# A change to a kernel

A Trainium2 kernel in raw Bass. Each change is traced through the code before it is run; then its result is given, and at the end why.

## The inputs

From the reference program:

~~~python
kernel_name = 'mk_conv_preact_d2_conv_nchw256_49dd4a'
_drawn_inputs = setup_inputs
def setup_inputs(seed: int = 0):
    np.random.seed(seed)
    _w = jnp.asarray
    def _rec_inputs():
        import jax
        import jax.numpy as jnp
        _gk = jax.random.key(seed)
        x = -0.0002023 + 1 * jax.random.normal(jax.random.fold_in(_gk, 1), (8, 256, 56, 56), jnp.float32)
        return x
    x = _rec_inputs()
    def _L0_conv_setup():
        import jax, jax.numpy as jnp
        import numpy as np
        KH, KW = (3, 3)
        PAD = 1
        STRIDE = 1
        IN_CH, OUT_CH = (256, 256)
        SPARSITY = 0.9
        key = jax.random.key(seed)
        kx, kw, km = jax.random.split(key, 3)
        x = jax.random.normal(kx, (8, IN_CH, 56, 56), dtype=jnp.float32)
        in_feats = IN_CH * KH * KW
        w_dense = jax.random.normal(kw, (OUT_CH, in_feats), dtype=jnp.float32) * 0.05
        mask = (jax.random.uniform(km, (OUT_CH, in_feats)) > SPARSITY).astype(jnp.float32)
        weight = w_dense * mask
        return {'x': x, 'weight': weight}
    _L0_conv_all = _L0_conv_setup()
    _L0_conv_in = {k: v for k, v in _L0_conv_all.items() if k in ('weight', )}
    del _L0_conv_all
    def _L1_conv_setup():
        import jax, jax.numpy as jnp
        from jax import lax
        import numpy as np
        WS = 4
        DIM = 8
        HEADS = 32
        TOT = 256
        CIN = 256
        COUT = 256
        NS = 1
        BN_EPS = 1e-05
        def _avg_pool5(x):
            s = lax.reduce_window(x, 0.0, lax.add, (1, 1, 5, 5), (1, 1, 1, 1), [(0, 0), (0, 0), (2, 2), (2, 2)])
            return s / 25.0
        key = jax.random.key(seed)
        k0, k1, k2 = jax.random.split(key, 3)
        B, H, W = (4, 192, 192)
        x = jax.random.normal(k0, (B, CIN, H, W), jnp.float32)
        qkv_w = jax.random.normal(k1, (3 * TOT, CIN), jnp.float32) * 0.02
        proj_w = jax.random.normal(k2, (COUT, TOT * (1 + NS)), jnp.float32) * 0.02
        bn_gamma = jnp.ones((COUT,), jnp.float32)
        bn_beta = jnp.zeros((COUT,), jnp.float32)
        bn_mean = jnp.zeros((COUT,), jnp.float32)
        bn_var = jnp.ones((COUT,), jnp.float32)
        return {'x': x, 'qkv_w': qkv_w, 'proj_w': proj_w, 'bn_gamma': bn_gamma, 'bn_beta': bn_beta, 'bn_mean': bn_mean, 'bn_var': bn_var}
    _L1_conv_all = _L1_conv_setup()
    _L1_conv_in = {k: v for k, v in _L1_conv_all.items() if k in ('qkv_w', 'proj_w', 'bn_gamma', 'bn_beta', 'bn_mean', 'bn_var', )}
    del _L1_conv_all
    return {
        "x": x,
        "L0_conv_weight": _L0_conv_in["weight"],
        "L1_conv_qkv_w": _L1_conv_in["qkv_w"],
        "L1_conv_proj_w": _L1_conv_in["proj_w"],
        "L1_conv_bn_gamma": _L1_conv_in["bn_gamma"],
        "L1_conv_bn_beta": _L1_conv_in["bn_beta"],
        "L1_conv_bn_mean": _L1_conv_in["bn_mean"],
        "L1_conv_bn_var": _L1_conv_in["bn_var"],
    }
def setup_inputs(seed=0):
    import zlib
    import numpy as np
    out = dict(_drawn_inputs(seed))
    spreads = {'L1_conv_bn_gamma': (1.0, 0.6),
     'L1_conv_bn_beta': (0.0, 0.1),
     'L1_conv_bn_mean': (0.0, 0.1),
     'L1_conv_bn_var': (1.0, 0.6)}
    factors = {}
    for name, (base, spread) in spreads.items():
        noise = np.random.default_rng([zlib.crc32(name.encode()), seed]).standard_normal(out[name].shape)
        drawn = base * np.exp(spread * noise) if base else spread * noise
        out[name] = jnp.asarray(drawn.astype(out[name].dtype))
    for name, factor in factors.items():
        out[name] = (out[name] * factor).astype(out[name].dtype)
    return out
~~~

## The kernel

This version passes the check below. Parts that the changes do not touch are left out, as marked.

~~~python
import numpy as np
import concourse.bass as bass
from concourse import mybir
from contextlib import ExitStack
F32 = mybir.dt.float32
F32R = mybir.dt.float32r
ALU = mybir.AluOpType
ACT = mybir.ActivationFunctionType
AXIS = mybir.AxisListType
B, C, H, W = 8, 256, 56, 56
P = 128
KT = C // P
MT = C // P
HW = H * W
TAPS = 3
PADW = W + 2
PRODUCTS = (1, 2, 0, 3)
PARTS = ((0, 0), (0, 1), (1, 0))
PAIRS = W // 2
CONV_H = 14
CONV_CHUNKS = H // CONV_H
CONV_IN = CONV_H + 2
CONV_N = CONV_H * PAIRS
CONV_D = KT * CONV_IN * PAIRS
CONV_STEPS = CONV_CHUNKS * len(PRODUCTS)
XP_STEPS = 2 * CONV_CHUNKS - 1
TAPS_K = KT * TAPS * C
WS = 4
TOK = WS * WS
WIN_PER_ROW = W // WS
ROWS = H // WS
ROW_TOK = WIN_PER_ROW * TOK
NWIN = 8
TT = NWIN * TOK
WINDOWS = ROWS * WIN_PER_ROW
TILES = -(-WINDOWS // NWIN)
RING = 4 * TT
CHUNKS = 7
CHUNK = HW // CHUNKS
DIM = 8
G = 2 * C // P
QUADS = P // 32
HEADS_Q = 32 // DIM
QW = HEADS_Q * (DIM + 1)
HEADS_B = G * HEADS_Q
SLOTS = NWIN + 1
GN_GROUP = C // 32
GN_EPS = 1e-5
BN_EPS = 1e-5
DEN_EPS = 1e-15
POOL_SCALE = 1.0 / 25.0
HEAD_ROWS = ROWS - 2
HEAD = HEAD_ROWS * ROW_TOK
DMA = 16
WARM_GROUP_NORM, WARM_FIRST_ROW, WARM_START = 4, 16, 22
CONSTS = 10
BANK_Q = 0
BANK_KV = 1
BANK_O = 2
BANK_A = 4
BANK_G, GCOL = 4, 500
BANK_IDLE = 1
BANK_C = ((4, 5), (6, 7))
def tile_units(t):
    return 2 if (t + 1) * NWIN <= WINDOWS else 1
def tiles_from(row):
    return sum(1 for t in range(TILES) if min((t * NWIN + NWIN - 1) // WIN_PER_ROW, ROWS - 1) == row)
def parts_of_row(row, size):
    first, end = row * WIN_PER_ROW, (row + 1) * WIN_PER_ROW
    while first < end:
        stop = min(end, (first // size + 1) * size)
        yield first, stop - first
        first = stop
def parts_of_tile(t):
    first, end = t * NWIN, min((t + 1) * NWIN, WINDOWS)
    while first < end:
        row, col = divmod(first, WIN_PER_ROW)
        n = min(end - first, WIN_PER_ROW - col)
        yield row, col, n, first - t * NWIN
        first += n
NORM_AT = {r: r * WIN_PER_ROW // NWIN - 3 for r in range(ROWS)}
STATS_AT = {1 + 3 * c: c for c in range(CHUNKS)}
LOOPED = TILES - 3
GN_AT = TILES - 2
def rows_at(table, j):
    return [r for r, at in table.items() if at == j]
def build(nc, x, w_conv, w_q, w_kv, w_proj, bn, gavg, pool_m, ident, hmask, vinit, out):
    ctx = ExitStack()
    with ctx:
        def sb(name, shape, dtype=F32):
            return ctx.enter_context(nc.sbuf_tensor(name, shape, dtype))
        def sem(name):
            return ctx.enter_context(nc.semaphore(name))
        wc = sb("wc", [P, 2, 4, KT * TAPS, C], F32R)
        wq = sb("wq", [P, 2, KT, C], F32R)
        wkv = sb("wkv", [P, 2, KT, 2 * C], F32R)
        wp = sb("wp", [P, QUADS, C])
        bnp = sb("bnp", [P, 4, MT])
        gav = sb("gav", [P, P])
        poolm = sb("poolm", [TT, TT], F32R)
        idn = sb("idn", [P, P])
        hm = sb("hm", [P, HEADS_Q])
        hm4 = sb("hm4", [P, 4 * QW])
        vwin = sb("vwin", [TT, NWIN])
        vmask = sb("vmask", [TT, 2])
# ... lines 106 to 114 left out
        dev = sb("dev", [P, 8, KT])
        gn0 = sb("gn0", [P, 2, KT])
        gn1 = sb("gn1", [P, 2, KT])
        bni = sb("bni", [P, MT])
# ... lines 119 to 137 left out
        ps = ctx.enter_context(nc.psum_tensor("ps", [P, 8, 512], F32))
# ... lines 139 to 150 left out
        w_loaded = sem("w_loaded")
# ... lines 152 to 156 left out
        gsum_done = sem("gsum_done")
# ... lines 158 to 165 left out
        v_ready = sem("v_ready")
        vp_ready = sem("vp_ready")
        q_ready = sem("q_ready")
        qraw_ready = sem("qraw_ready")
        at_ready = sem("at_ready")
        y_ready = sem("y_ready")
# ... lines 172 to 185 left out
        gn_var = sem("gn_var")
# ... lines 187 to 194 left out
        masked = sem("masked")
# ... lines 196 to 203 left out
        def xs_row(par, mt, row, n=ROW_TOK):
            return xs[:, bass.ds(par, 1), mt, bass.ds(row * ROW_TOK, n)]
        def held(eng, value):
            return value if isinstance(value, int) else eng.to_reg(value)
        def alone(eng, value):
            value = held(eng, value)
            eng.wait_ge(w_loaded, DMA)
            return value
        @block.sync
        def _(sp):
            def load_x(img, part):
                lo, hi, loaded = ((0, HEAD, x_loaded), (HEAD, HW, x_tail_loaded))[part]
                for kt in range(KT):
                    sp.dma_start(xs[:, bass.ds(img % 2, 1), kt, lo:hi],
                                 x[bass.ds(img, 1), kt * P:(kt + 1) * P, lo:hi].rearrange("o p n -> p o n")).then_inc(loaded, DMA)
            def store_row(b, row):
                t = ((row + 1) * WIN_PER_ROW - 1) // NWIN
                sp.wait_ge(out_ready, alone(sp, b * TILES + t + 1))
                for mt in range(MT):
                    sp.dma_start(out[bass.ds(b, 1), mt * P:(mt + 1) * P, row * ROW_TOK:(row + 1) * ROW_TOK]
                                 .rearrange("o p n -> p o n"),
                                 xs_row(b % 2, mt, row)).then_inc(stored, DMA)
            sp.dma_start(bnp[:], bn).then_inc(bn_loaded, DMA)
            sp.dma_start(wspace[:, 0:TAPS * TAPS_K], w_conv).then_inc(w_loaded, DMA)
            sp.dma_start(gav[:], gavg).then_inc(gav_loaded, DMA)
            load_x(0, 0)
            load_x(0, 1)
            for dst, src in ((wq_raw, w_q), (wkv_raw, w_kv), (poolm_raw, pool_m), (idn[:], ident), (hm[:], hmask),
                             (vwin[:], vinit[:, NWIN, 0, 0:NWIN])):
                sp.dma_start(dst, src).then_inc(c_loaded, DMA)
            for g in range(G):
                sp.dma_start(wp[32 * g:32 * g + 32], w_proj[:, g, :].rearrange("(q i) o -> i q o", q=QUADS)).then_inc(c_loaded, DMA)
            sp.wait_ge(c_loaded, CONSTS * DMA)
            sp.wait_ge(x_loaded, KT * DMA)
            sp.wait_ge(x_tail_loaded, KT * DMA)
            sp.wait_ge(w_ready, len(PRODUCTS))
            load_x(1, 0)
            load_x(1, 1)
            with sp.Fori(0, B - 2) as b:
                for row in range(HEAD_ROWS):
                    store_row(b, row)
                sp.wait_ge(stored, alone(sp, (b * ROWS + HEAD_ROWS) * (MT * DMA)))
                load_x(b + 2, 0)
                for row in range(HEAD_ROWS, ROWS):
                    store_row(b, row)
                sp.wait_ge(stored, alone(sp, (b + 1) * (MT * ROWS * DMA)))
                load_x(b + 2, 1)
            for b in (B - 2, B - 1):
                for row in range(ROWS):
                    store_row(b, row)
            sp.wait_ge(stored, B * MT * ROWS * DMA)
        @block.tensor
        def _(pe):
            def keep_warm(n, bank=BANK_IDLE):
                for _ in range(n):
                    nc.tensor.matmul(ps[:, bank, :], wkv[:, 0, 0, 0:P], wkv[:, 0, 0, :], start=True, stop=True)
            def conv(img, first=False):
                with pe.Fori(0, CONV_CHUNKS) as c:
                    for kk, k in enumerate(PRODUCTS):
# ... lines 263 to 266 left out
                        for mt in range(MT):
# ... lines 268 to 279 left out
                            last.then_inc(conv_done, 1)
            def group_sums(n, steps=(0, 1)):
                for s in steps:
                    if s == 1 and len(steps) == 2:
                        keep_warm(WARM_GROUP_NORM)
                    pe.wait_ge(gn_in, 2 * n + s + 1)
                    src = mv[:, :, 0] if s == 0 else dev[:, 1, :]
                    nc.tensor.matmul(ps[:, BANK_G, GCOL + s * KT:GCOL + (s + 1) * KT], gav[:], src,
                                     start=True, stop=True).then_inc(gsum_done, 1)
            def keys_values(n, e):
                pe.wait_ge(xh_low, n)
                for i, (part_w, part_x) in enumerate(PARTS):
                    for kt in range(KT):
                        last = nc.tensor.matmul(ps[0:TT, BANK_KV, :], xt[:, part_x, e, kt, :], wkv[:, part_w, kt, :],
                                                start=(i == 0 and kt == 0), stop=(i == len(PARTS) - 1 and kt == KT - 1))
                last.then_inc(kv_done, 1)
            def q_of_tile(e):
                for mt in range(MT):
                    for i, (part_w, part_x) in enumerate(PARTS):
                        for kt in range(KT):
                            last = nc.tensor.matmul(ps[:, BANK_Q, mt * TT:(mt + 1) * TT],
                                                    wq[:, part_w, kt, mt * P:(mt + 1) * P], xt[:, part_x, e, kt, :],
                                                    start=(i == 0 and kt == 0), stop=(i == len(PARTS) - 1 and kt == KT - 1))
                last.then_inc(q_done, 1)
            def pooled(n):
                pe.wait_ge(kv_low, n)
                for part in range(2):
                    last = nc.tensor.matmul(ps[0:TT, BANK_KV, :], poolm[:], kv_part[:, part, :],
                                            start=(part == 0), stop=(part == 1))
                last.then_inc(pool_done, 1)
            def keys_times_values(h, e, units):
                for gg in range(2):
                    for r in range(2 * units):
                        for q in range(QUADS):
                            k0 = h * C + gg * P + 32 * q
                            v0 = (gg * QUADS + q) * QW
                            last = nc.tensor.matmul(
                                ps[32 * q:32 * q + 32, BANK_A + r, (h * 2 + gg) * 2 * QW:(h * 2 + gg + 1) * 2 * QW],
                                kr[32 * r:32 * r + 32, e, k0:k0 + 32],
                                ve[32 * r:32 * r + 32, e, :, h, v0:v0 + QW], start=True, stop=True)
                if h == 1:
                    last.then_inc(ktv_done, 1)
            def attend(e, units):
                for u in range(units):
                    for g in range(G):
                        for r in range(2):
                            for c in range(4):
                                w = 4 * u + c
                                k0 = ((g % 2) * 2 + w % 2) * QW
                                last = nc.tensor.matmul(
                                    ps[32 * c:32 * c + 32, BANK_O + r, (u * G + g) * QW:(u * G + g + 1) * QW],
                                    qs[64 * r:64 * r + 64, g, e, w * 32:w * 32 + 32],
                                    kvm[64 * r:64 * r + 64, g // 2, w // 2, k0:k0 + QW],
                                    start=True, stop=True)
                last.then_inc(att_done, 1)
            def project(e, units):
                n = units * TT // 2
                for mt in range(MT):
                    for q in range(QUADS):
                        last = nc.tensor.matmul(ps[:, BANK_Q, mt * TT:mt * TT + n],
                                                wp[:, q, mt * P:(mt + 1) * P], at[:, q, e, 0:n],
                                                start=(q == 0), stop=(q == QUADS - 1))
                last.then_inc(proj_done, 1)
            def turn(n, units):
                pe.wait_ge(ao_ready, n)
                for r in range(2):
                    for u in range(units):
                        last = nc.tensor.transpose(ps[:, BANK_O + r, u * P:(u + 1) * P],
                                                   ao[:, (2 * r + u) * P:(2 * r + u + 1) * P], idn[:])
                    last.then_inc(tr_done, 1)
            def tile(b, T, e, s=None, sums=None):
                first, final = s == 0, s == TILES - 1
                units = 1 if final else 2
                n0, n1, n2 = held(pe, T), held(pe, T + 1), held(pe, T + 2)
                pe.wait_ge(w_loaded, DMA)
                pe.wait_ge(v_ready, n1)
                if not first:
                    pe.wait_ge(masked, n0)
                keys_times_values(0, e, units)
                pe.wait_ge(w_loaded, DMA)
                pe.wait_ge(vp_ready, n1)
                keys_times_values(1, e, units)
                if sums is not None:
                    group_sums(sums, (0,))
                if not final:
                    pe.wait_ge(xh_low, n2)
                    pe.wait_ge(q_ready, n1)
                    if not first:
                        pe.wait_ge(y_ready, n0)
                    q_of_tile(1 - e)
                    keys_values(n2, 1 - e)
                pe.wait_ge(w_loaded, DMA)
                pe.wait_ge(masked, n1)
                pe.wait_ge(q_ready, n1)
                pe.wait_ge(qp_ready, n1)
                if not first:
                    pe.wait_ge(at_ready, n0)
                attend(e, units)
                if sums is not None:
                    group_sums(sums, (1,))
                if not first and not final:
                    pe.wait_ge(at_ready, n0)
                    pe.wait_ge(q_ready, n2)
                    project(1 - e, 2)
                if not final:
                    pooled(n2)
                turn(n1, units)
            def attention(b, last_image):
                t0 = held(pe, b * TILES + 1)
                pe.wait_ge(xh_low, t0)
                q_of_tile(0)
                keys_values(t0, 0)
                pooled(t0)
                tile(b, b * TILES, 0, 0)
                with pe.Fori(0, LOOPED // 2) as i:
                    for e in (1, 0):
                        tile(b, b * TILES + i * 2 + (2 - e), e)
                for s in range(LOOPED + 1, TILES):
                    tile(b, b * TILES + s, s % 2, s, 2 * b + 2 if s == GN_AT and not last_image else None)
            def last_tiles(b):
                for t in (TILES - 2, TILES - 1):
                    pe.wait_ge(at_ready, b * TILES + t + 1)
                    pe.wait_ge(y_ready, b * TILES + t + 1)
                    project(t % 2, tile_units(t))
            pe.wait_ge(gav_loaded, DMA)
            group_sums(0, (0,))
            group_sums(0, (1,))
            for _ in range(WARM_START):
                nc.tensor.matmul(ps[:, BANK_IDLE, 0:P], gav[:], gav[:], start=True, stop=True)
            conv(0, first=True)
            group_sums(1)
            pe.wait_ge(att_w_low, 2)
            pe.wait_ge(c_loaded, CONSTS * DMA)
            with pe.Fori(0, B - 1) as b:
                attention(b, False)
                conv(b + 1)
                last_tiles(b)
                group_sums(2 * b + 3)
                keep_warm(WARM_FIRST_ROW)
                pe.wait_ge(y_ready, (b + 1) * TILES + 1)
            attention(B - 1, True)
            last_tiles(B - 1)
        @block.scalar
        def _(act):
            def root(n):
                act.wait_ge(gn_var, n + 1)
                nc.scalar.activation(dev[:, 3, :], dev[:, 2, :], ACT.Sqrt).then_inc(root_ready, 1)
            def split(v, kk, first=False):
                act.wait_ge(d_ready, v + 1)
                if not first:
                    act.wait_ge(conv_done, 2 * v - 2)
                nc.scalar.copy(dp[:, kk % 2, 0, :], dt[:, kk % 2, :]).then_inc(d_high, 1)
            def split_rest(img):
                with act.Fori(0, CONV_CHUNKS - 1) as c:
                    for kk in range(4):
                        split(img * CONV_STEPS + c * 4 + 2 + kk, kk)
                for kk in (2, 3):
                    split(img * CONV_STEPS + CONV_STEPS - 4 + kk, kk)
            def split_tile(b, t):
                act.wait_ge(xh_ready, b * TILES + t + 1)
                if t >= 2:
                    act.wait_ge(kv_done, b * TILES + t - 1)
                o = t * TT % RING
                nc.scalar.copy(xt[:, 0, t % 2], xh[:, :, o:o + TT]).then_inc(xh_high, 1)
            def keys_values(b, t):
                act.wait_ge(kv_done, b * TILES + t + 1)
                if t >= 1:
                    act.wait_ge(pool_done, b * TILES + t)
                nc.scalar.copy(kv_part[:, 0, :], ps[0:TT, BANK_KV, :])
                if t >= 2:
                    act.wait_ge(ktv_done, b * TILES + t - 1)
                nc.scalar.activation(kr[:, t % 2, 0:C], ps[0:TT, BANK_KV, 0:C], ACT.Relu)
                for e in range(2):
                    last = nc.scalar.activation(
                        ve[:, t % 2, e, 0].rearrange("p (n m) -> p n m", m=DIM + 1)[:, :, 0:DIM],
                        ps[0:TT, BANK_KV, C:2 * C].rearrange("p (n m) -> p n m", m=DIM),
                        ACT.Copy, scale=vmask[:, e:e + 1])
                last.then_inc(v_ready, 1)
            def pooled_keys_values(b, t):
                act.wait_ge(pool_done, b * TILES + t + 1)
                nc.scalar.activation(kr[:, t % 2, C:2 * C], ps[0:TT, BANK_KV, 0:C], ACT.Relu, scale=POOL_SCALE)
                for e in range(2):
                    last = nc.scalar.activation(
                        ve[:, t % 2, e, 1].rearrange("p (n m) -> p n m", m=DIM + 1)[:, :, 0:DIM],
                        ps[0:TT, BANK_KV, C:2 * C].rearrange("p (n m) -> p n m", m=DIM),
                        ACT.Copy, scale=vmaskp[:, e:e + 1])
                last.then_inc(vp_ready, 1)
            def q_of_tile(b, t):
                act.wait_ge(q_done, b * TILES + t + 1)
                if t >= 1:
                    act.wait_ge(qsum_ready, b * TILES + t)
                nc.scalar.copy(qraw[:], ps[:, BANK_Q, 0:MT * TT]).then_inc(qraw_ready, 1)
                if t >= 2:
                    act.wait_ge(att_done, b * TILES + t - 1)
                for a in range(2):
                    last = nc.scalar.activation(
                        qs[:, 0:MT, t % 2, :].rearrange("p m (w a t) -> p m w a t", a=2, t=TOK)[:, :, :, a, :],
                        ps[:, BANK_Q, 0:MT * TT].rearrange("p (m w t) -> p m w t", m=MT, t=TOK),
                        ACT.Relu, scale=qmask[:, a:a + 1])
                last.then_inc(q_ready, 1)
            def batch_norm(b, t):
                n = tile_units(t) * TT // 2
                act.wait_ge(proj_done, b * TILES + t + 1)
                if t >= 1:
                    act.wait_ge(out_ready, b * TILES + t)
                for mt in range(MT):
                    last = nc.scalar.activation(yb[:, mt, 0:n], ps[:, BANK_Q, mt * TT:mt * TT + n],
                                                ACT.Identity, bias=bns[:, mt:mt + 1], scale=bni[:, mt:mt + 1])
                last.then_inc(y_ready, 1)
            def turned(b, t):
                n = tile_units(t)
                for r in range(2):
                    act.wait_ge(tr_done, 2 * (b * TILES + t) + r + 1)
                    last = nc.scalar.copy(
                        at[:, 2 * r:2 * r + 2, t % 2, 0:n * 64].rearrange("p a (w t) -> p w a t", t=TOK),
                        ps[:, BANK_O + r, 0:n * P].rearrange("p (w a t) -> p w a t", a=2, t=TOK))
                last.then_inc(at_ready, 1)
            def attention(b, last_image):
                split_tile(b, 0)
                split_tile(b, 1)
                for s in range(-1, TILES):
                    if 0 <= s and s + 2 < TILES:
                        split_tile(b, s + 2)
                    if s + 1 < TILES:
                        q_of_tile(b, s + 1)
                        keys_values(b, s + 1)
                        pooled_keys_values(b, s + 1)
                    if 1 <= s < TILES - 1:
                        batch_norm(b, s - 1)
                    if not last_image and s == GN_AT:
                        root(2 * b + 2)
                    if 0 <= s:
                        turned(b, s)
            act.wait_ge(bn_step, 1)
            nc.scalar.activation(bnt[:, 1, :], bnt[:, 0, :], ACT.Sqrt).then_inc(bn_ready, 1)
            act.wait_ge(w_loaded, DMA)
            for n, k in enumerate((0, 3, 1, 2)):
                if n >= 2:
                    act.wait_ge(w_step, n + 2)
                nc.scalar.copy(wc[:, 0, k], wprod[k]).then_inc(w_high, 1)
            root(0)
            for kk in range(2):
                split(kk, kk, first=True)
            act.wait_ge(c_loaded, CONSTS * DMA)
            nc.scalar.copy(wkv[:, 0], wkv_raw).then_inc(att_w_high, 1)
            nc.scalar.copy(wq[:, 0], wq_raw).then_inc(att_w_high, 1)
            nc.scalar.copy(poolm[:], poolm_raw).then_inc(y_ready, 1)
            split_rest(0)
            root(1)
            act.wait_ge(bn_step, 9)
            with act.Fori(0, B - 1) as b:
                attention(b, False)
                for kk in range(2):
                    split((b + 1) * CONV_STEPS + kk, kk, first=True)
                split_rest(b + 1)
                for t in (TILES - 2, TILES - 1):
                    batch_norm(b, t)
                root(2 * b + 3)
            attention(B - 1, True)
            for t in (TILES - 2, TILES - 1):
                batch_norm(B - 1, t)
        @block.vector
        def _(dve):
            def flat(ap):
                return ap.rearrange("p o n -> p (o n)")
            def step(n, k, ins):
                ins.then_inc(gn_step, 1)
                dve.wait_ge(gn_step, 8 * n + k)
            def group_norm_start(n, stats, dst):
                channel_stats(n, stats)
                group_means(n, dst)
                group_variances(n)
            def channel_stats(n, stats):
                for kt in range(KT):
                    last = nc.vector.bn_aggr(mv[:, kt, :], stats[:, kt, :, :].rearrange("p c s -> p (c s)"))
                last.then_inc(gn_in, 1)
            def group_means(n, dst):
                dve.wait_ge(gn_in, 2 * n + 1)
                dve.wait_ge(gsum_done, 2 * n + 1)
                step(n, 1, nc.vector.tensor_copy(dst[:, 0, :], ps[:, BANK_G, GCOL:GCOL + KT]))
                step(n, 2, nc.vector.tensor_tensor(dev[:, 0, :], mv[:, :, 0], dst[:, 0, :], ALU.subtract))
                step(n, 3, nc.vector.tensor_tensor(dev[:, 7, :], dev[:, 0, :], dev[:, 0, :], ALU.mult))
                nc.vector.tensor_tensor(dev[:, 1, :], dev[:, 7, :], mv[:, :, 1], ALU.add).then_inc(gn_in, 1)
            def group_variances(n):
                dve.wait_ge(gsum_done, 2 * n + 2)
                nc.vector.tensor_scalar(dev[:, 2, :], ps[:, BANK_G, GCOL + KT:GCOL + 2 * KT], GN_EPS, None,
                                        ALU.add).then_inc(gn_var, 1)
            def group_norm_end(n, dst):
                dve.wait_ge(gn_var, n + 1)
                dve.wait_ge(root_ready, n + 1)
                step(n, 4, nc.vector.reciprocal(dev[:, 4, :], dev[:, 3, :]))
                step(n, 5, nc.vector.tensor_tensor(dev[:, 5, :], dev[:, 4, :], dev[:, 2, :], ALU.mult))
                step(n, 6, nc.vector.tensor_tensor(dev[:, 6, :], dev[:, 5, :], dev[:, 3, :], ALU.add))
                step(n, 7, nc.vector.tensor_scalar(dev[:, 7, :], dev[:, 6, :], 0.5, None, ALU.mult))
                step(n, 8, nc.vector.reciprocal(dst[:, 1, :], dev[:, 7, :]))
            def stats_x(par, c):
                for kt in range(KT):
                    last = nc.vector.bn_stats(st0[:, kt, c, :],
                                              flat(xs[:, bass.ds(par, 1), kt, c * CHUNK:(c + 1) * CHUNK]))
                return last
            def fill_xp(par, row, rows, to):
# ... lines 581 to 585 left out
                return last
            def first_chunk(img, par):
                for col in (0, PADW - 1):
                    nc.vector.memset(xp[:, :, 1:CONV_IN, col], 0.0)
                nc.vector.memset(xp[:, :, 0, :], 0.0)
                fill_xp(par, 0, CONV_IN - 1, 1).then_inc(xp_ready, 1)
            def next_chunk(img, par, c, edge):
# ... lines 593 to 597 left out
                fill_xp(par, c * CONV_H + CONV_IN - 1, CONV_H - edge, 2).then_inc(xp_ready, 1)
            def product_inputs(img, c, kk, first=False):
                if kk == 0:
                    dve.wait_ge(xp_ready, alone(dve, img * XP_STEPS + c * 2 + 1))
                if not first:
                    dve.wait_ge(d_low, alone(dve, (img * CONV_CHUNKS + c) * 4 + kk - 1))
                d = [xp[:, :, :, j:j + W - 1:2].rearrange("p k y x -> p (k y) x") for j in range(4)]
                in0, in1, op = ((d[0], d[2], ALU.subtract), (d[1], d[2], ALU.add),
                                (d[2], d[1], ALU.subtract), (d[1], d[3], ALU.subtract))[PRODUCTS[kk]]
                nc.vector.tensor_tensor(dt[:, kk % 2, :].rearrange("p (y x) -> p y x", x=PAIRS),
                                        in0, in1, op).then_inc(d_ready, 1)
            def low_parts(v, kk):
                dve.wait_ge(d_high, v + 1)
                nc.vector.tensor_tensor(dp[:, kk % 2, 1, :], dt[:, kk % 2, :], dp[:, kk % 2, 0, :].bitcast(F32),
                                        ALU.subtract).then_inc(d_low, 1)
            def conv(img):
# ... lines 614 to 646 left out
                dve.wait_ge(st1_done, alone(dve, (img + 1) * (CONV_CHUNKS * MT)))
            def normalize_row(b, row):
                end = min((row + 1) * WIN_PER_ROW - 1, WINDOWS - 1) // NWIN
                if end >= 4:
                    dve.wait_ge(xh_high, b * TILES + end - 3)
                for first, n in parts_of_row(row, 4 * NWIN):
                    o = first * TOK % RING
                    col = first - row * WIN_PER_ROW
                    for kt in range(KT):
                        src = xs[:, bass.ds(b % 2, 1), kt, row * ROW_TOK:(row + 1) * ROW_TOK]
                        last = nc.vector.tensor_scalar(
                            xh[:, kt, o:o + n * TOK].rearrange("p (w r c) -> p w r c", r=WS, c=WS),
                            src.rearrange("p o (r w c) -> p (o w) r c", r=WS, c=WS)[:, col:col + n],
                            gn1[:, 0, kt:kt + 1], gn1[:, 1, kt:kt + 1], ALU.subtract, ALU.mult)
                last.then_inc(xh_ready, tiles_from(row))
            def tile_low(b, t):
                o = t * TT % RING
                dve.wait_ge(xh_high, b * TILES + t + 1)
                nc.vector.tensor_tensor(xt[:, 1, t % 2], xh[:, :, o:o + TT], xt[:, 0, t % 2].bitcast(F32),
                                        ALU.subtract).then_inc(xh_low, 1)
            def kv_low_part(b, t):
                dve.wait_ge(v_ready, b * TILES + t + 1)
                nc.vector.tensor_tensor(kv_part[:, 1, :], ps[0:TT, BANK_KV, :], kv_part[:, 0, :].bitcast(F32),
                                        ALU.subtract).then_inc(kv_low, 1)
            def weights(b, t):
                n = tile_units(t) * HEADS_B
                o = ps[0:TT, BANK_O:BANK_O + 2, 0:n * (DIM + 1)].rearrange("p r (h m) -> p r h m", m=DIM + 1)
                dve.wait_ge(att_done, b * TILES + t + 1)
                nc.vector.tensor_scalar(den[:, :, 0:n], o[:, :, :, DIM], DEN_EPS, None, ALU.add).then_inc(den_ready, 1)
                dve.wait_ge(den_ready, b * TILES + t + 1)
                nc.vector.reciprocal(rcp[:, :, 0:n], den[:, :, 0:n]).then_inc(rcp_ready, 1)
            def outputs(b, t):
                n = tile_units(t) * HEADS_B
                o = ps[0:TT, BANK_O:BANK_O + 2, 0:n * (DIM + 1)].rearrange("p r (h m) -> p r h m", m=DIM + 1)
                dve.wait_ge(rcp_ready, b * TILES + t + 1)
                if t >= 1:
                    dve.wait_ge(tr_done, 2 * (b * TILES + t))
                nc.vector.tensor_tensor(
                    ao[:].rearrange("p (r h m) -> p r h m", r=2, m=DIM)[:, :, 0:n, :], o[:, :, :, 0:DIM],
                    rcp[:, :, 0:n].unsqueeze(3).to_broadcast([TT, 2, n, DIM]),
                    ALU.mult).then_inc(ao_ready, 1)
            def mask(b, t):
                n = 2 * tile_units(t)
                dve.wait_ge(ktv_done, b * TILES + t + 1)
                nc.vector.tensor_tensor(
                    kvm[:, :, 0:n].rearrange("p h r c -> p r h c"),
                    ps[:, BANK_A:BANK_A + n, 0:8 * QW].rearrange("p r (h c) -> p r h c", h=2),
                    hm4[:].unsqueeze(1).unsqueeze(1).to_broadcast([P, n, 2, 4 * QW]),
                    ALU.mult).then_inc(masked, 1)
            def pooled_q(b, t):
                dve.wait_ge(qsum_ready, b * TILES + t + 1)
                if t >= 2:
                    dve.wait_ge(att_done, b * TILES + t - 1)
                for a in range(2):
                    last = nc.vector.tensor_scalar(
                        qs[:, MT:G, t % 2, :].rearrange("p m (w a t) -> p m w a t", a=2, t=TOK)[:, :, :, a, :],
                        qsum[:].rearrange("p (m w t) -> p m w t", m=MT, t=TOK),
                        qmaskp[:, a:a + 1], 0.0, ALU.mult, ALU.max)
                last.then_inc(qp_ready, 1)
            def attention(b, last_image):
                for row in range(ROWS):
                    if NORM_AT[row] < -1:
                        normalize_row(b, row)
                tile_low(b, 0)
                tile_low(b, 1)
                for s in range(-1, TILES):
                    if not last_image and s == GN_AT:
                        group_means(2 * b + 2, gn0)
                    if 0 <= s:
                        mask(b, s)
                        if s + 2 < TILES:
                            tile_low(b, s + 2)
                    if not last_image and s == GN_AT + 1:
                        group_norm_end(2 * b + 2, gn0)
                    for row in rows_at(NORM_AT, s):
                        normalize_row(b, row)
                    if 0 <= s:
                        weights(b, s)
                    if not last_image and s == GN_AT:
                        group_variances(2 * b + 2)
                    if s + 1 < TILES:
                        kv_low_part(b, s + 1)
                    if 0 <= s:
                        outputs(b, s)
                    if s + 1 < TILES:
                        pooled_q(b, s + 1)
                    if not last_image:
                        if s in STATS_AT:
                            if STATS_AT[s] == 0:
                                dve.wait_ge(x_loaded, (b + 2) * (KT * DMA))
                            if STATS_AT[s] == CHUNKS - 1:
                                dve.wait_ge(x_tail_loaded, (b + 2) * (KT * DMA))
                            stats_x((b + 1) % 2, STATS_AT[s]).then_inc(st0_done, 1)
                        if s == GN_AT - 1:
                            dve.wait_ge(st0_done, alone(dve, (b + 2) * CHUNKS))
                            channel_stats(2 * b + 2, st0)
                if not last_image:
                    first_chunk(b + 1, (b + 1) % 2)
                    product_inputs(b + 1, 0, 0, first=True)
                    product_inputs(b + 1, 0, 1, first=True)
                    low_parts((b + 1) * CONV_STEPS, 0)
            nc.vector.memset(ve[:], 0.0).then_inc(set_up, 1)
            for q in range(QUADS):
                nc.vector.memset(qmask[32 * q:32 * q + 32, q % 2:q % 2 + 1], 1.0)
                nc.vector.memset(qmask[32 * q:32 * q + 32, 1 - q % 2:2 - q % 2], 0.0)
                nc.vector.memset(qmaskp[32 * q:32 * q + 32, q % 2:q % 2 + 1], POOL_SCALE)
                last = nc.vector.memset(qmaskp[32 * q:32 * q + 32, 1 - q % 2:2 - q % 2], 0.0)
            last.then_inc(set_up, 1)
            dve.wait_ge(bn_loaded, DMA)
            nc.vector.tensor_scalar(bnt[:, 0, :], bnp[:, 3, :], BN_EPS, None, ALU.add).then_inc(bn_step, 1)
            dve.wait_ge(bn_step, 1)
            dve.wait_ge(bn_ready, 1)
            nc.vector.reciprocal(bnt[:, 2, :], bnt[:, 1, :]).then_inc(bn_step, 1)
            dve.wait_ge(bn_step, 2)
            nc.vector.tensor_tensor(bnt[:, 3, :], bnt[:, 2, :], bnt[:, 0, :], ALU.mult).then_inc(bn_step, 1)
            dve.wait_ge(bn_step, 3)
            nc.vector.tensor_tensor(bnt[:, 4, :], bnt[:, 3, :], bnt[:, 1, :], ALU.add).then_inc(bn_step, 1)
            dve.wait_ge(bn_step, 4)
            nc.vector.tensor_scalar(bnt[:, 5, :], bnt[:, 4, :], 0.5, None, ALU.mult).then_inc(bn_step, 1)
            dve.wait_ge(bn_step, 5)
            nc.vector.reciprocal(bnt[:, 2, :], bnt[:, 5, :]).then_inc(bn_step, 1)
# ... lines 768 to 775 left out
            def w_do(n, ins):
                ins.then_inc(w_step, 1)
                dve.wait_ge(w_step, n)
            g0, gsum, g1, g2 = wprod
            dve.wait_ge(w_loaded, DMA)
            w_do(1, nc.vector.tensor_tensor(wouter, g0, g2, ALU.add))
            w_do(2, nc.vector.tensor_tensor(gsum, wouter, g1, ALU.add))
            w_do(3, nc.vector.tensor_scalar(gsum, gsum, 0.5, None, ALU.mult))
            w_do(4, nc.vector.tensor_tensor(g1, wouter, g1, ALU.subtract))
            w_do(5, nc.vector.tensor_scalar(g1, g1, 0.5, None, ALU.mult))
            def taps_low(k):
                dve.wait_ge(w_high, len(PRODUCTS))
                nc.vector.tensor_tensor(wc[:, 1, k], wprod[k], wc[:, 0, k].bitcast(F32),
                                        ALU.subtract).then_inc(w_ready, 1)
            taps_low(PRODUCTS[0])
            dve.wait_ge(x_loaded, KT * DMA)
            for c in range(CHUNKS):
                if c == CHUNKS - 1:
                    dve.wait_ge(x_tail_loaded, KT * DMA)
                stats_x(0, c).then_inc(st0_done, 1)
            dve.wait_ge(st0_done, CHUNKS)
            dve.wait_ge(conv_added, 4)
            group_norm_start(0, st0, gn0)
            group_norm_end(0, gn0)
            first_chunk(0, 0)
            product_inputs(0, 0, 0, first=True)
            product_inputs(0, 0, 1, first=True)
# ... lines 803 to 807 left out
            nc.vector.tensor_tensor(wq[:, 1], wq_raw, wq[:, 0].bitcast(F32), ALU.subtract).then_inc(att_w_low, 1)
            dve.wait_ge(c_loaded, CONSTS * DMA)
            dve.wait_ge(set_up, 2)
            for n in range(4):
# ... lines 812 to 817 left out
            dve.wait_ge(set_up, 4)
            nc.vector.tensor_scalar(vmaskp[:], vmask[:], POOL_SCALE, None, ALU.mult).then_inc(set_up, 1)
            for par in range(2):
                for e in range(2):
# ... lines 822 to 826 left out
            group_norm_start(1, st1, gn1)
            group_norm_end(1, gn1)
            with dve.Fori(0, B - 1) as b:
                attention(b, False)
                conv(b + 1)
                group_norm_start(2 * b + 3, st1, gn1)
                group_norm_end(2 * b + 3, gn1)
            attention(B - 1, True)
        @block.gpsimd
        def _(pool):
            def pool_q(b, t):
                n = b * TILES + t
                pool.wait_ge(qraw_ready, n + 1)
                col = qraw[:].rearrange("p (a c) -> p a c", c=WS)
                hcol = qh[:].rearrange("p (a c) -> p a c", c=WS)
                nc.gpsimd.tensor_tensor(qm[:], col[:, :, 1], col[:, :, 2], ALU.add).then_inc(q_step, 1)
                pool.wait_ge(q_step, 6 * n + 1)
                nc.gpsimd.tensor_tensor(hcol[:, :, 3], qm[:], col[:, :, 3], ALU.add)
                nc.gpsimd.tensor_tensor(hcol[:, :, 0], qm[:], col[:, :, 0], ALU.add).then_inc(q_step, 1)
                pool.wait_ge(q_step, 6 * n + 2)
                nc.gpsimd.tensor_tensor(hcol[:, :, 1:3], hcol[:, :, 0:1].to_broadcast([P, MT * TT // WS, 2]),
                                        col[:, :, 3:4].to_broadcast([P, MT * TT // WS, 2]),
                                        ALU.add).then_inc(q_step, 1)
                pool.wait_ge(q_step, 6 * n + 3)
                row_ = qh[:].rearrange("p (a r c) -> p a r c", r=WS, c=WS)
                srow = qsum[:].rearrange("p (a r c) -> p a r c", r=WS, c=WS)
                mid = qm[:].rearrange("p (a c) -> p a c", c=WS)
                nc.gpsimd.tensor_tensor(mid, row_[:, :, 1, :], row_[:, :, 2, :], ALU.add).then_inc(q_step, 1)
                pool.wait_ge(q_step, 6 * n + 4)
                if t >= 1:
                    pool.wait_ge(qp_ready, n)
                nc.gpsimd.tensor_tensor(srow[:, :, 3, :], mid, row_[:, :, 3, :], ALU.add).then_inc(q_step, 1)
                nc.gpsimd.tensor_tensor(srow[:, :, 0, :], mid, row_[:, :, 0, :], ALU.add).then_inc(q_step, 1)
                pool.wait_ge(q_step, 6 * n + 6)
                nc.gpsimd.tensor_tensor(srow[:, :, 1:3, :],
                                        srow[:, :, 0:1, :].to_broadcast([P, MT * NWIN, 2, WS]),
                                        row_[:, :, 3:4, :].to_broadcast([P, MT * NWIN, 2, WS]),
                                        ALU.add).then_inc(qsum_ready, 1)
            def add_tile(b, t):
                pool.wait_ge(y_ready, alone(pool, b * TILES + t + 2))
                for row, col, n, first in parts_of_tile(t):
                    for mt in range(MT):
                        xrow = xs_row(b % 2, mt, row).rearrange("p o (r w c) -> p (o w) r c", r=WS, c=WS)[:, col:col + n]
                        last = nc.gpsimd.tensor_tensor(
                            xrow, yb[:, mt, first * TOK:(first + n) * TOK].rearrange("p (w r c) -> p w r c", r=WS, c=WS),
                            xrow, ALU.add)
                last.then_inc(out_ready, 1)
            with pool.Fori(0, B) as b:
                for s in range(-1, TILES):
                    if s + 1 < TILES:
                        pool_q(b, s + 1)
                    if 1 <= s < TILES - 1:
                        add_tile(b, s - 1)
                for t in (TILES - 2, TILES - 1):
                    add_tile(b, t)
def kernel(x, L0_conv_weight, L1_conv_qkv_w, L1_conv_proj_w, L1_conv_bn_gamma, L1_conv_bn_beta,
           L1_conv_bn_mean, L1_conv_bn_var):
    import concourse.bacc as bacc
    from concourse.bass_utils import run_bass_kernel_spmd
    def channels_first(w, split):
        return np.ascontiguousarray(w.reshape((split, P) + w.shape[1:]).swapaxes(0, 1))
    conv = channels_first(np.asarray(L0_conv_weight).reshape(C, C, TAPS * TAPS).transpose(1, 2, 0), KT)
    heads = np.asarray(L1_conv_qkv_w).reshape(C // DIM, 3, DIM, C).transpose(3, 1, 0, 2).reshape(C, 3 * C)
    qkv = channels_first(heads, KT)
    proj = channels_first(np.asarray(L1_conv_proj_w).T, G)
    bn = np.stack([np.asarray(v).reshape(MT, P).T for v in
                   (L1_conv_bn_gamma, L1_conv_bn_beta, L1_conv_bn_mean, L1_conv_bn_var)], axis=1)
    chan = np.arange(P)
    gavg = (chan[:, None] // GN_GROUP == chan[None, :] // GN_GROUP).astype(np.float32) / GN_GROUP
    tok = np.arange(TT)
    y, xx = tok % TOK // WS, tok % WS
    pool_m = ((tok[:, None] // TOK == tok[None, :] // TOK) & (abs(y[:, None] - y[None, :]) <= 2)
              & (abs(xx[:, None] - xx[None, :]) <= 2)).astype(np.float32)
    hmask = (chan[:, None] % 32 // DIM == np.arange(HEADS_Q)[None, :]).astype(np.float32)
    vinit = np.zeros((TT, SLOTS, 2 * C // 32, 32), np.float32)
    vinit[tok, NWIN, :, tok // TOK] = 1.0
    arrays = {
        "x": np.asarray(x).reshape(B, C, HW), "w_conv": conv,
        "w_q": np.ascontiguousarray(qkv[:, :, 0:C]), "w_kv": np.ascontiguousarray(qkv[:, :, C:]),
        "w_proj": proj, "bn": np.ascontiguousarray(bn), "gavg": gavg, "pool_m": pool_m,
        "ident": np.eye(P, dtype=np.float32), "hmask": hmask, "vinit": vinit.reshape(TT, SLOTS, 2, C),
    }
    nc = bacc.Bacc("TRN2", target_bir_lowering=False, num_devices=1)
    args = [nc.dram_tensor(n, a.shape, F32, kind="ExternalInput").ap() for n, a in arrays.items()]
    out = nc.dram_tensor("out", (B, C, H, W), F32, kind="ExternalOutput").ap()
    build(nc, *args, out.rearrange("b c h w -> b c (h w)"))
    r = run_bass_kernel_spmd(nc, [arrays], core_ids=[0])
    return r.results[0]["out"]
~~~

## The check

Each version is built for the chip and then run in the instruction-level simulator with its race detector on. The run must end, and the outputs must be finite and agree with the reference within bounds. A version can fail by a data race, a semaphore race, a deadlock, NaN or inf, wrong values, a read of memory that it has not written, or a refusal by the build. The simulator fills memory that was never written with NaN and refuses most reads of bytes that still belong to an earlier tile. The race detector takes semaphore waits and drains, with what follows from them, as order. Queue order serves between TensorE's matmuls and transposes, except in the row-tile case below; on another engine it does not order a compute instruction's write after an earlier compute instruction's read, whatever the distance. It also counts as data races, when nothing orders them, two engines on one PSUM bank and 32-partition quadrant, reads included; two matmuls from different row tiles of one tiling mode into one bank and quadrant; and two Pool instructions in which different Q7 cores both read or both write the same 16 partitions, the cores being counted from each operand's start partition. A wait on an engine's compute instruction covers its earlier compute instructions. Most reads of SBUF or PSUM bytes last written under another tensor's name are refused, padding included.

## Change 1, to the kernel above

~~~diff
--- before.py
+++ after.py
@@ -80,8 +80,8 @@
         first += n
 NORM_AT = {r: r * WIN_PER_ROW // NWIN - 3 for r in range(ROWS)}
 STATS_AT = {1 + 3 * c: c for c in range(CHUNKS)}
-LOOPED = TILES - 3
-GN_AT = TILES - 2
+LOOPED = TILES - 5
+GN_AT = TILES - 3
 def rows_at(table, j):
     return [r for r, at in table.items() if at == j]
 def build(nc, x, w_conv, w_q, w_kv, w_proj, bn, gavg, pool_m, ident, hmask, vinit, out):
@@ -351,51 +351,57 @@
                 first, final = s == 0, s == TILES - 1
                 units = 1 if final else 2
                 n0, n1, n2 = held(pe, T), held(pe, T + 1), held(pe, T + 2)
-                pe.wait_ge(w_loaded, DMA)
-                pe.wait_ge(v_ready, n1)
-                if not first:
-                    pe.wait_ge(masked, n0)
-                keys_times_values(0, e, units)
-                pe.wait_ge(w_loaded, DMA)
-                pe.wait_ge(vp_ready, n1)
-                keys_times_values(1, e, units)
-                if sums is not None:
-                    group_sums(sums, (0,))
                 if not final:
                     pe.wait_ge(xh_low, n2)
                     pe.wait_ge(q_ready, n1)
-                    if not first:
-                        pe.wait_ge(y_ready, n0)
+                    if s not in (0, 1):
+                        pe.wait_ge(y_ready, held(pe, T - 1))
                     q_of_tile(1 - e)
+                    pe.wait_ge(vp_ready, n1)
                     keys_values(n2, 1 - e)
+                pe.wait_ge(w_loaded, DMA)
+                pe.wait_ge(vp_ready, n1)
+                if not first:
+                    pe.wait_ge(masked, n0)
+                for h in range(2):
+                    keys_times_values(h, e, units)
+                if sums is not None:
+                    group_sums(sums, (0,))
+                if not first:
+                    turn(n0, 2)
+                if s not in (0, 1):
+                    pe.wait_ge(at_ready, held(pe, T - 1))
+                    if not final:
+                        pe.wait_ge(q_ready, n2)
+                    else:
+                        pe.wait_ge(y_ready, held(pe, T - 1))
+                    project(e, 2)
+                if not final:
+                    pooled(n2)
+                free = held(pe, T)
                 pe.wait_ge(w_loaded, DMA)
                 pe.wait_ge(masked, n1)
                 pe.wait_ge(q_ready, n1)
                 pe.wait_ge(qp_ready, n1)
                 if not first:
-                    pe.wait_ge(at_ready, n0)
+                    pe.wait_ge(at_ready, free)
                 attend(e, units)
                 if sums is not None:
                     group_sums(sums, (1,))
-                if not first and not final:
-                    pe.wait_ge(at_ready, n0)
-                    pe.wait_ge(q_ready, n2)
-                    project(1 - e, 2)
-                if not final:
-                    pooled(n2)
-                turn(n1, units)
             def attention(b, last_image):
                 t0 = held(pe, b * TILES + 1)
                 pe.wait_ge(xh_low, t0)
                 q_of_tile(0)
                 keys_values(t0, 0)
                 pooled(t0)
-                tile(b, b * TILES, 0, 0)
+                for s in range(2):
+                    tile(b, b * TILES + s, s, s)
                 with pe.Fori(0, LOOPED // 2) as i:
-                    for e in (1, 0):
-                        tile(b, b * TILES + i * 2 + (2 - e), e)
-                for s in range(LOOPED + 1, TILES):
+                    for e in range(2):
+                        tile(b, b * TILES + i * 2 + (2 + e), e)
+                for s in range(LOOPED + 2, TILES):
                     tile(b, b * TILES + s, s % 2, s, 2 * b + 2 if s == GN_AT and not last_image else None)
+                turn(held(pe, (b + 1) * TILES), 1)
             def last_tiles(b):
                 for t in (TILES - 2, TILES - 1):
                     pe.wait_ge(at_ready, b * TILES + t + 1)
@@ -503,13 +509,15 @@
                     if s + 1 < TILES:
                         q_of_tile(b, s + 1)
                         keys_values(b, s + 1)
+                    if 1 <= s:
+                        turned(b, s - 1)
+                    if 2 <= s:
+                        batch_norm(b, s - 2)
+                    if s + 1 < TILES:
                         pooled_keys_values(b, s + 1)
-                    if 1 <= s < TILES - 1:
-                        batch_norm(b, s - 1)
                     if not last_image and s == GN_AT:
                         root(2 * b + 2)
-                    if 0 <= s:
-                        turned(b, s)
+                turned(b, TILES - 1)
             act.wait_ge(bn_step, 1)
             nc.scalar.activation(bnt[:, 1, :], bnt[:, 0, :], ACT.Sqrt).then_inc(bn_ready, 1)
             act.wait_ge(w_loaded, DMA)
@@ -710,25 +718,22 @@
                 tile_low(b, 0)
                 tile_low(b, 1)
                 for s in range(-1, TILES):
+                    if 1 <= s:
+                        weights(b, s - 1)
+                        outputs(b, s - 1)
+                    if not last_image and s == GN_AT + 1:
+                        group_variances(2 * b + 2)
+                        group_norm_end(2 * b + 2, gn0)
+                    if 0 <= s and s + 2 < TILES:
+                        tile_low(b, s + 2)
+                    for row in rows_at(NORM_AT, s):
+                        normalize_row(b, row)
                     if not last_image and s == GN_AT:
                         group_means(2 * b + 2, gn0)
                     if 0 <= s:
                         mask(b, s)
-                        if s + 2 < TILES:
-                            tile_low(b, s + 2)
-                    if not last_image and s == GN_AT + 1:
-                        group_norm_end(2 * b + 2, gn0)
-                    for row in rows_at(NORM_AT, s):
-                        normalize_row(b, row)
-                    if 0 <= s:
-                        weights(b, s)
-                    if not last_image and s == GN_AT:
-                        group_variances(2 * b + 2)
                     if s + 1 < TILES:
                         kv_low_part(b, s + 1)
-                    if 0 <= s:
-                        outputs(b, s)
-                    if s + 1 < TILES:
                         pooled_q(b, s + 1)
                     if not last_image:
                         if s in STATS_AT:
@@ -740,9 +745,12 @@
                         if s == GN_AT - 1:
                             dve.wait_ge(st0_done, alone(dve, (b + 2) * CHUNKS))
                             channel_stats(2 * b + 2, st0)
+                        if s == TILES - 1:
+                            first_chunk(b + 1, (b + 1) % 2)
+                            product_inputs(b + 1, 0, 0, first=True)
+                weights(b, TILES - 1)
+                outputs(b, TILES - 1)
                 if not last_image:
-                    first_chunk(b + 1, (b + 1) % 2)
-                    product_inputs(b + 1, 0, 0, first=True)
                     product_inputs(b + 1, 0, 1, first=True)
                     low_parts((b + 1) * CONV_STEPS, 0)
             nc.vector.memset(ve[:], 0.0).then_inc(set_up, 1)
@@ -875,8 +883,8 @@
                 for s in range(-1, TILES):
                     if s + 1 < TILES:
                         pool_q(b, s + 1)
-                    if 1 <= s < TILES - 1:
-                        add_tile(b, s - 1)
+                    if 2 <= s:
+                        add_tile(b, s - 2)
                 for t in (TILES - 2, TILES - 1):
                     add_tile(b, t)
 def kernel(x, L0_conv_weight, L1_conv_qkv_w, L1_conv_proj_w, L1_conv_bn_gamma, L1_conv_bn_beta,
~~~

### Trace

1. The diff by hunk, with TILES = ceil(196/8) = 25.
- Constants: `LOOPED` 22 to 20, `GN_AT` 23 to 22.
- PE `tile`: q and kv of s+1 (banks 0, 1) come first, then ktv of s (banks 4 to 7), turn of s-1 (banks 2, 3), project of s-2 (bank 0), pooled of s+1 (bank 1), attend of s. Waits on `v_ready`, `y_ready`, `at_ready` and `vp_ready` move.
- PE `attention`: tiles 0 and 1 unrolled, 2 to 21 looped, 22 to 24 unrolled, and a last `turn`.
- ACT: `turned(s-1)` and `batch_norm(s-2)` precede the pooled copy; `turned(24)` comes last.
- DVE: weights and outputs lag by one; `group_variances` and `group_norm_end` run at GN_AT+1, before `mask`; `first_chunk` and one `product_inputs` move into s = 24.
- Pool: `add_tile(s-2)`.

2. Tile coverage. The loop runs `LOOPED // 2` = 10 trips with T = 25b+2i+2+e, giving 2 to 21. `range(22, 25)` gives the rest, with `s % 2` equal to the parity. In the loop s is None, so `s not in (0, 1)` is true and `final` false. Every tile is met once. `turn(held(pe, (b + 1) * TILES), 1)` turns tile 24.

3. Bank 0. Before q(s+1), the last project was of s-3. `batch_norm(t)` brings `y_ready` to 25b+t+2, the extra 1 coming from the `poolm` copy. The wait for T-1 = 25b+s-1 therefore names t = s-3, and `q_ready` n1 covers the reads of q(s). Project(s-2) waits for `q_ready` n2, the reads of q(s+1). In tile 24 it waits `y_ready` 25b+23, batch norm of 21, and tile 23 had already awaited `q_ready` 25b+25, ACT's read of q(24). In `last_tiles`, 25b+24 names batch norm of 22. All match.

4. Bank 1. kv(s+1) waits `vp_ready` n1, ACT's pooled reads of s. pooled(s+1) waits `kv_low`, whose DVE read itself follows `v_ready`. The cycle is ordered.

5. Banks 2 and 3. turn(s-1) waits `ao_ready` n0, the end of outputs(s-1). attend(s) waits `at_ready` T, turned(s-1). `ao` is rewritten after `tr_done` 2(25b+t). `at` of parity s-1 is rewritten by turned(s-1) after batch norm of s-3 awaited that project. kvm: mask(s) follows the `att_done` wait in weights(s-1). These hold.

6. Can the engines block each other? For a middle s = 10, PE needs xh_low of 11 (DVE trip 8+1), q and vp of 10 (ACT trip 9), mask 9, then outputs 9 (DVE trip 10, needing attend 9, already issued). Project 8 needs turned 8 (ACT trip 9). pooled 11 needs kv_low 11, which follows mask 10, which needs ktv 10, already issued. attend 10 needs turned 9 (ACT trip 10), after turn 9. Batch norm of t needs add_tile(t-1), on Pool trip t+1, which precedes it. In trip 22, `root` waits `gn_var` from DVE trip 23, which needs attend(22), `tr_done` of 21 and the second group sum; ACT has already delivered the pooled values of 23 and PE needs nothing later from ACT for these. No cycle appears.

7. xh ring. Row r is normalised at j = floor(14r/8)-3, with end at most j+5, so the newest tile overwritten is at most j+1, read by `tile_low` in trip j-1. The `att_done` wait in `weights(b, s - 1)` follows PE's wait on mask(j-1), a DVE instruction after that read. That orders the write after the read even though DVE queue order would not.

8. Bank 4 around group norm, the first sum. Bank 4 is also BANK_G, columns 500 to 503. In tile 22 `group_sums(sums, (0,))` follows ktv(22). `group_means` reads the bank after `gsum_done`, and PE's next access to bank 4 is the second group sum, behind `masked` n1 and `gn_in` 2n+2. Closed for the first read.

9. Bank 4, the second sum. DVE reads it in `group_variances`: `ps[:, BANK_G, GCOL + KT:GCOL + 2 * KT]`, in trip 23, after weights(22) and outputs(22) and before mask(23). PE issues that sum at the end of tile 22 and goes on to tile 23, where ktv(23) writes banks 4 to 7 in all four quadrants. What holds ktv(23) behind the DVE read? For tile 23, T = 25b+23:
- `xh_low` 25b+25: `tile_low(24)`, DVE trip 22.
- `q_ready` 25b+24: ACT trip 22.
- `y_ready` 25b+22: batch norm of 20, ACT trip 22.
- `vp_ready` 25b+24: pooled copy of 23, ACT trip 22, placed before `root(2 * b + 2)`, so the wait on `gn_var` inside `root` does not help.
- `masked` 25b+23: mask(22), DVE trip 22.
- `w_loaded`: long satisfied.
None follows `group_variances`.

10. Could an earlier PE wait carry the order? pooled(23), in tile 22, waits `kv_low` of 23, DVE trip 22, again before it. `turn(n0, 2)` in tile 23 waits `ao_ready` of outputs(22), but it stands after ktv(23), and outputs(22) precedes the read too. Before the change the read stood in trip GN_AT ahead of `kv_low_part(b, s + 1)`, and pooled of that tile waited for it before the next ktv; this link is gone.

11. Does different-column access excuse it? ktv uses columns 0 to 287 and the read 502 to 503. The Trainium skill's PSUM page states that TensorE writing and VectorE reading one bank and quadrant collide even at disjoint columns. All partitions are touched, so every quadrant overlaps.

12. Remaining places. Pool covers 0 to 22, then 23 and 24. `first_chunk` follows `group_norm_end` on DVE, in trip 23. Whether `xp` or `dt` share bytes with attention buffers lies in left-out lines. The internal waits of PE `conv` on banks 4 to 7 are left out as well.

13. Weighing. The tile pipeline counts agree and no cycle appears. The unordered pair of `group_variances` and ktv(23) on bank 4 occurs in image 0 and is missing an edge on every schedule. The forecast is a reported PSUM bank race between VectorE's read and TensorE's write.

Verdict before the run: it fails with a data race (chance of passing: 4 in 100).

### Result

The version failed with a data race.

~~~text
PsumBankConflict: PSUM bank conflict (core 0): DVE READ(ps) and the earlier PE WRITE(ps) both use PSUM bank 4, partitions 0-31, and nothing orders them: the earlier instruction is PE instruction #4307 and engine DVE is only synchronized with PE instructions through #4288.
Prior Instruction I-1830 :  PE Matmult wait:S[masked]>=R[PE_tmp_1605] out=[dt.float32@ps_set+2048:[[4096, 32], [1, 72]]] in=[dt.float32@ve_set+1152:[[2304, 32], [576, 2], [1, 36]], dt.float32@kr_set+512:[[1024, 32], [1, 32]]] start_tensor_calc=True stop_tensor_calc=True tile_size=(32, 32) tile_position=(0, 0) 
Current Instruction I-6697 : DVE TensorScalarPtr wait:S[gsum_done]>=R[DVE_tmp_6694] out=[dt.float32@dev_set+4:[[16, 128], [1, 2]]] in=[dt.float32@ps_set+2550:[[4096, 128], [1, 2]], 0.00001] op0=AluOpType.add reverse0=False op1=AluOpType.bypass reverse1=False apply_transpose=False is_tensor_scalar_addr=False is_scalar_tensor_tensor=False is_tensor_tensor_scan=False negate_second_output=False  update:S[gn_var]++1
~~~

## Trying a fix

Steps 9 and 10 found it: matmul #4307 is `keys_times_values` of tile 23, writing bank 4, and DVE's read is `group_variances`. #4288 bounds DVE's knowledge. PE must await `gn_var` 2b+3 before that tile; the last image never raises it.

~~~diff
--- before.py
+++ after.py
@@ -401,4 +401,6 @@
                         tile(b, b * TILES + i * 2 + (2 + e), e)
                 for s in range(LOOPED + 2, TILES):
+                    if s == GN_AT + 1 and not last_image:
+                        pe.wait_ge(gn_var, 2 * b + 3)
                     tile(b, b * TILES + s, s % 2, s, 2 * b + 2 if s == GN_AT and not last_image else None)
                 turn(held(pe, (b + 1) * TILES), 1)
~~~

`gn_var` reaches 2b+3 only when the read is done, so every bank 4 write of tile 23 follows it. The new wait could deadlock, but the read needs only attend(22), turn(21) and the second sum, all issued in tile 22, and `root` blocks none of them. The next increment comes after the counted ones from the same engine. The remaining risk is the early `first_chunk`, whose buffers are in left-out lines. Chance of passing: 82 in 100.

The patched version passed the check.

The run confirms the missing `gn_var` edge; the patch, not run on a chip, cures the fault. It adds more order than needed: the wait stands ahead of q(24) and kv(24), which use banks 0 and 1. Just before `keys_times_values(h, e, units)` would do. "needs only attend(22), turn(21) and the second sum" is false: DVE's earlier work also needs q(23), kv(23) and `keys_times_values` of 22, also from tile 22.

## Why change 1 failed

The check and the PSUM page of the Trainium skill require order between two engines on one bank and quadrant, whatever the columns.

In the starting kernel the read preceded `kv_low_part(b, s + 1)` and `outputs(b, s)` in trip 23. PE waited for both, in `pooled(n2)` and `turn(n1, units)`, before tile 24's products.

Where the accesses overlap in time, that page gives `PSUM_COLLISION`, status 1004 and wrong read data; not run on a chip.

The trace in hindsight. The forecast was right, and by the real cause. Step 9 decided it, with step 10 excluding an inherited order; waits 25b+25, 25b+24, 25b+22 and 25b+23 recount correctly, as do columns 0 to 287 and 502 to 503.

Step 1 is false where it says that the wait on `v_ready` moves: the diff removes it from PE, and the wait on `vp_ready` n1, which ACT raises later for the same tile, covers it.

Step 7 is false for j = 0: "The `att_done` wait in `weights(b, s - 1)`" does not exist in trip 0, where row 2 overwrites part of tile 1. The order comes instead through `kv_low` of tile 0, PE `pooled`, `pool_done`, ACT's later `split_tile(b, 2)` and `xh_high` in `tile_low(b, 2)`.

Step 12 left `xp`, `dt` and `conv` open as unprinted; the patched version, which keeps the new pipeline order, settles those and the deadlock question for the simulator only.

To carry over. When a PSUM read shares a bank and quadrant with a pipelined matmul output and is moved to a later trip, list every wait ahead of the next matmul into that bank and quadrant and check that one is met only after the read, whatever the columns.
